# A change to a kernel

A Trainium2 kernel in raw Bass. Each change is traced through the code before it is run; then its result is given, and at the end why.

## The inputs

From the reference program:

~~~python
kernel_name = 'mk_flamingo_gated_d1_seqx_r4_7cdfb2'
~~~

The reference program's inputs, by name, type and shape:

~~~text
x: float32 [8, 512, 256]
ctx_512: float32 [8, 512, 128]
g_xattn: float32 [1]
g_ffn: float32 [1]
L0_xattn_Wq: float32 [256, 1024]
L0_xattn_Wk: float32 [128, 1024]
L0_xattn_Wv: float32 [128, 1024]
L0_xattn_Wo: float32 [1024, 256]
L0_xattn_bo: float32 [256]
L0_ffn_gate_w: float32 [8, 256]
L0_ffn_expert_w: float32 [8, 256, 256]
L0_ffn_expert_b: float32 [8, 256]
~~~

## The kernel

This version passes the check below. Parts that the changes do not touch are left out, as marked.

~~~python
import math
from contextlib import ExitStack
import concourse.bass as bass
from concourse import mybir
F32 = mybir.dt.float32
F32R = mybir.dt.float32r
F16 = mybir.dt.float16
ALU = mybir.AluOpType
ACT = mybir.ActivationFunctionType
AX = mybir.AxisListType
P = 128
BATCHES, TOKENS, DIM = 8, 512, 256
CTX, HEADS, HEAD = 128, 16, 64
INNER = HEADS * HEAD
EXPERTS = 8
TT = TOKENS // P
LC = DIM // P
PAIRS = HEADS // 2
HALVES = INNER // 512
EC = EXPERTS * DIM // 512
GROUP = 2
EPS = 1e-5
SCALE = HEAD ** -0.5
P_SHIFT = 7 * math.log(2.0)
V_RANGE = 30000.0
ROUNDS = PAIRS // GROUP
MT = TT // 2
HH = HEADS // HALVES
PRO, FIRST, LOOP, LAST, EPI = "pro", "first", "loop", "last", "epi"
def jobs_of(kind, h, t):
    jobs = []
    if h % 2 == 0 and t == 0:
        jobs.append(("k", (h + 2) // 2 % PAIRS))
    if h % 2 and t == TT - 1:
        jobs.append(("q", (h + 3) // 2 % PAIRS))
    if h % 2 and t == 2:
        jobs.append(("ot", (h - 3) // 2 % PAIRS))
    if h % 4 == 2 and t in (1, 3):
        jobs.append(("wo", (h - 6) // 4 % ROUNDS, t // 2))
    jobs += PLACED.get((h, t), [])
    absent = {FIRST: [("ot", PAIRS - 1)] + [("wo", ROUNDS - 1, j) for j in range(MT)] + EXPERT_JOBS,
              LOOP: [], LAST: NEXT_JOBS}[kind]
    return [name for name in jobs if name not in absent]
NEXT_JOBS = [("xt", 0), ("xt", 1), ("bound",), ("q", 0), ("k", 0)] + [("v", t, 0) for t in range(TT)] + [("q", 1)]
PLACED = {
    (0, 2): [("v", 0, 1)], (2, 2): [("v", 1, 1)], (4, 2): [("v", 2, 1)], (6, 2): [("v", 3, 1)],
    (4, 1): [("x2t", 0)], (4, 3): [("x2t", 1)], (5, 1): [("router",)], (6, 0): [("logits",)],
    (8, 1): [("gates",), ("expert", 0, 0)], (8, 2): [("expert", 0, 1)], (8, 3): [("bias", 0), ("bias", 1)],
    (9, 2): [("bound",)], (12, 1): [("xt", 0)], (12, 2): [("xt", 1)],
    (14, 2): [("v", 0, 0)], (15, 0): [("v", 1, 0)], (15, 1): [("v", 2, 0)], (15, 2): [("v", 3, 0)],
}
for _n in range(2, TT * EC):
    _h = 8 + _n // 2
    PLACED.setdefault((_h, (_n % 2) if _h % 2 else 3 * (_n % 2)), []).append(("expert", _n // EC, _n % EC))
SUMMED = [name for _at in sorted(PLACED) for name in PLACED[_at] if name[0] in ("bias", "expert")]
EXPERT_JOBS = [name for _at in sorted(PLACED) for name in PLACED[_at]
               if name[0] in ("x2t", "router", "logits", "gates", "bias", "expert")]
JOBS = {PRO: NEXT_JOBS, EPI: [("ot", PAIRS - 1)] + [("wo", ROUNDS - 1, j) for j in range(MT)] + EXPERT_JOBS}
for _kind in (FIRST, LOOP, LAST):
    JOBS[_kind] = [name for _h in range(HEADS) for _t in range(TT) for name in jobs_of(_kind, _h, _t)]
SPLIT = ("q", "k", "v", "xt", "ot", "x2t")
HI = {kind: [n for n in names if n[0] in SPLIT] for kind, names in JOBS.items()}
BANKS = 3
assert len(JOBS[LOOP]) % BANKS == 0
VALUES_SLOT = 2
ROW_UNIT = 3
LOGITS_AT = (6, 2)
ROUTE_SLOTS = [(6, 3), (7, 0), (7, 1), (7, 2), (7, 3), (8, 0)]
def maximum_at(kind, h, t):
    g, u = (h + 1, t + TT // 2) if t < TT // 2 else (h + 2, t - TT // 2)
    return (g, u) if g < HEADS or kind != LAST else None
def taken_in(kind, h, t):
    names = jobs_of(kind, *((h, t - 1) if t else (h - 1, TT - 1))) if (h, t) != (0, 0) else []
    return names + (jobs_of(kind, h, t) if (h, t) == (HEADS - 1, TT - 1) else [])
class Iteration:
    def __init__(self, kind, b):
        self.kind, self.b = kind, b
    def start(self, lists):
        n = {kind: len(names) for kind, names in lists.items()}
        return {PRO: 0, FIRST: n[PRO], LOOP: (self.b - 1) * n[LOOP] + (n[PRO] + n[FIRST]),
                LAST: n[PRO] + n[FIRST] + (BATCHES - 2) * n[LOOP],
                EPI: n[PRO] + n[FIRST] + (BATCHES - 2) * n[LOOP] + n[LAST]}[self.kind]
    def done(self, lists, name):
        return self.start(lists) + (lists[self.kind].index(name) + 1)
    def done_before(self, lists, name):
        before = {FIRST: PRO, LOOP: LOOP, LAST: LOOP, EPI: LAST}[self.kind]
        return self.start(lists) - (len(lists[before]) - lists[before].index(name) - 1)
    def bank(self, name):
        start = len(JOBS[PRO]) + len(JOBS[FIRST]) if self.kind == LOOP else self.start(JOBS)
        return (start + JOBS[self.kind].index(name)) % BANKS
def build(nc, x, kv_t, g_xattn, g_ffn, wq, wk, wv, wo, bo, gate_t, expert_t, expert_b, out):
# ... lines 92 to 95 left out
    with ctx:
        def sb(name, shape, dt=F32):
            return ctx.enter_context(nc.sbuf_tensor(name, shape, dt))
        def bank(name):
            return ctx.enter_context(nc.psum_tensor(name, [P, 512], F32))
        def sem(name):
            return ctx.enter_context(nc.semaphore(name))
# ... lines 103 to 126 left out
        QA = sb("QA", [P, 4, TOKENS], F32R)
        QB = sb("QB", [P, 4, TOKENS], F32R)
        KA = sb("KA", [P, 4, TOKENS], F32R)
        KB = sb("KB", [P, 4, TOKENS], F32R)
        pf = sb("pf", [P, TT, TOKENS])
        p_s = sb("p_s", [P, 2, 2, TT, TOKENS], F16)
# ... lines 133 to 140 left out
        v_div = sb("v_div", [P, 1])
        v_mul = sb("v_mul", [P, 1])
        o_mul = sb("o_mul", [P, 1])
        rden = sb("rden", [P, TT])
# ... lines 145 to 156 left out
        MX = [bank("MX0"), bank("MX1")]
        ST = [bank("ST0"), bank("ST1")]
        MB = [bank(f"MB{n}") for n in range(BANKS)]
        PV = bank("PV")
        flat = p_s[:, :, :, :, :].rearrange("p a b c d -> p (a b c d)").bitcast(F32)
        stage_q = pf[:, :, :].rearrange("p a b -> p (a b)")
        stage_k, stage_v = flat[:, 0:INNER], flat[:, INNER:2 * INNER]
        late_stage = acc[:, :, :].rearrange("p t d -> p (t d)")
        wq_in, wk_in, wv_in, small_in = sem("wq_in"), sem("wk_in"), sem("wv_in"), sem("small_in")
        late_in = sem("late_in")
        w_hi, w_lo = sem("w_hi"), sem("w_lo")
        late_hi, late_lo = sem("late_hi"), sem("late_lo")
        const_pool, const_dve = sem("const_pool"), sem("const_dve")
        tanh_done = sem("tanh_done")
        x_in, kv_in = sem("x_in"), sem("kv_in")
        x_bias = sem("x_bias")
        ln1_step, ln1_var, ln1_rstd, ln1_done = sem("ln1_step"), sem("ln1_var"), sem("ln1_rstd"), sem("ln1_done")
        ln2_step, ln2_var, ln2_rstd, ln2_done = sem("ln2_step"), sem("ln2_var"), sem("ln2_rstd"), sem("ln2_done")
        kv_hi, kv_lo = sem("kv_hi"), sem("kv_lo")
        kmax_step, kmax_done = sem("kmax_step"), sem("kmax_done")
        scale_step, scale_done, o_mul_done = sem("scale_step"), sem("scale_done"), sem("o_mul_done")
        job_ready, job_hi, job_free = sem("job_ready"), sem("job_hi"), sem("job_free")
        q_dup = [sem("q_dup0"), sem("q_dup1")]
        k_dup = [sem("k_dup0"), sem("k_dup1")]
        max_ready, max_free = sem("max_ready"), sem("max_free")
        st_ready, st_free = sem("st_ready"), sem("st_free")
        p_hi, p_lo = sem("p_hi"), sem("p_lo")
        pv_ready, den_ready, o_ready = sem("pv_ready"), sem("den_ready"), sem("o_ready")
        lg_shift, lg_exp, comb_ready = sem("lg_shift"), sem("lg_exp"), sem("comb_ready")
        gate_step, sum_step = sem("gate_step"), sem("sum_step")
        y_out = sem("y_out")
        block = ctx.enter_context(nc.Block())
        def max_count(b, h, t):
            return b * (HEADS * TT) + (h * TT + t + 1)
        def st_unit(b, h, t):
            last = isinstance(b, int) and (b, h) == (BATCHES - 1, HEADS - 1)
            return h * (TT + 1) + (t if t < ROW_UNIT or last else t + 1)
        def st_count(b, h, t):
            return b * (HEADS * (TT + 1)) + (st_unit(b, h, t) + 2)
        def st_bank(b, h, t):
            return ST[(st_unit(b, h, t) + 1) % 2]
        def row_unit(h):
            return (h - 1) * (TT + 1) + ROW_UNIT
        def row_count(b, h):
            if h == 0 and isinstance(b, int) and b == 0:
                return 1
            return b * (HEADS * (TT + 1)) + (row_unit(h) + 2)
        def row_bank(h):
            return ST[(row_unit(h) + 1) % 2]
        def half_count(b, h, j):
            return b * (HEADS * 2) + (h * 2 + j + 1)
        def head_count(b, h):
            return b * HEADS + (h + 1)
        def dup_count(b, p):
            return 16 * (b * (PAIRS // 2) + (p // 2 + 1))
# ... lines 212 to 216 left out
        def late_raw(n):
            return late_stage.rearrange("p (c n) -> p c n", c=4) if n < 2 else late_stage
        CONST_POOL = EXPERTS + 5
        CONST_DVE = 4
        def run(engine, step=None, slot=None, before=None, after=None):
            def turn(it):
                if before:
                    before(it)
                for h in range(HEADS):
                    if step:
                        step(it, h)
                    for t in range(TT if slot else 0):
                        slot(it, h, t)
                if after:
                    after(it)
            turn(Iteration(FIRST, 0))
            with engine.Fori(1, BATCHES - 1) as b:
                turn(Iteration(LOOP, b))
            turn(Iteration(LAST, BATCHES - 1))
        @block.sync
        def _(sp):
# ... lines 238 to 248 left out
            def copy(it, name):
                kind, p = name
                heads = slice(2 * (p % 2), 2 * (p % 2) + 2)
                dst, src, copied = ((QB[0:HEAD, heads, :], QA[0:HEAD, heads, :], q_dup) if kind == "q" else
                                    (KA[HEAD:P, heads, :], KA[0:HEAD, heads, :], k_dup))
                sp.wait_ge(job_hi, it.done(HI, name))
                sp.dma_start(dst.bitcast(F32), src.bitcast(F32)).then_inc(copied[p % 2], 16)
            for name in [name for name in JOBS[PRO] if name[0] in "qk"]:
                copy(Iteration(PRO, 0), name)
            def before(it):
                if it.kind != LAST:
                    sp.wait_ge(kmax_step, it.b + 1)
                    sp.wait_ge(kv_hi, it.b + 1)
                    sp.wait_ge(kv_lo, it.b + 1)
                    sp.dma_start(kvin[:, :], kv_v[:, bass.ds(it.b + 1, 1), :].rearrange("c a k -> c (a k)"))\
                      .then_inc(kv_in, 16)
            def step(it, h):
                if it.kind == FIRST and h < len(late):
                    if h:
                        sp.wait_ge(late_lo, h)
                    sp.dma_start(late_raw(h), late[h][0]).then_inc(late_in, 16)
                for t in range(TT):
                    for name in jobs_of(it.kind, h, t):
                        if name[0] in "qk":
                            copy(it, name)
                if h == 5 and it.kind != LAST:
                    sp.wait_ge(ln1_done, it.b + 1)
                    sp.wait_ge(x_bias, it.b + 1)
                    sp.dma_start(xin[:, :, :], x_v[:, bass.ds(it.b * TT + TT, TT), :]).then_inc(x_in, 16)
            def after(it):
                if it.kind != FIRST:
                    store(it)
            def store(it):
                m = it.b - 1
                sp.wait_ge(job_free, it.done(JOBS, SUMMED[-1]) + BANKS)
                sp.dma_start(out_v[:, bass.ds(m * TT, TT), :], acc[:, :, :]).then_inc(y_out, 16)
            run(sp, step, before=before, after=after)
            store(Iteration(EPI, BATCHES))
            sp.wait_ge(y_out, 16 * BATCHES + 16)
        @block.gpsimd
        def _(pool):
            pool.memset(ident[:, :], 0.0).then_inc(const_pool, 1)
            for e in range(EXPERTS):
                pool.memset(order[:, e:e + 1], float(EXPERTS - e)).then_inc(const_pool, 1)
            pool.memset(minus_half[:, :], -0.5).then_inc(const_pool, 1)
            pool.memset(v_s[:, 0, :, :, HEAD:HEAD + 1], 1.0).then_inc(const_pool, 1)
            pool.memset(v_s[:, 1, :, :, HEAD:HEAD + 1], 0.0).then_inc(const_pool, 1)
            pool.wait_ge(const_pool, EXPERTS + 4)
            pool.affine_select(out=ident[:, :], in_=ident[:, :], compare_op=ALU.not_equal, fill=1.0, base=0,
                               pattern=[[-1, P]], channel_multiplier=1).then_inc(const_pool, 1)
            def power(n, var, rstd_done):
                pool.wait_ge(var, n)
                pool.tensor_tensor(rstd[:, :], ve[:, :], minus_half[:, :], ALU.pow).then_inc(rstd_done, 1)
            power(1, ln1_var, ln1_rstd)
            def step(it, h):
                for j in range(2):
                    pool.wait_ge(p_hi, half_count(it.b, h, j))
                    pool.tensor_tensor(p_s[:, h % 2, 1, 2 * j:2 * j + 2, :], pf[:, 2 * j:2 * j + 2, :],
                                       p_s[:, h % 2, 0, 2 * j:2 * j + 2, :], ALU.subtract).then_inc(p_lo, 1)
                    if (h, j) == (3, 0) and it.kind != FIRST:
                        power(it.b, ln2_var, ln2_rstd)
                if it.kind == FIRST and h < len(late):
                    pool.wait_ge(late_hi, h + 1)
                    pool.tensor_tensor(late[h][2], late_raw(h), late[h][1].bitcast(F32), ALU.subtract)\
                        .then_inc(late_lo, 1)
                if h == 3:
                    pool.wait_ge(x_in, 16 * it.b + 16)
                    if it.kind == FIRST:
                        pool.wait_ge(const_dve, CONST_DVE)
                    else:
                        pool.wait_ge(job_free, it.done(JOBS, ("wo", ROUNDS - 1, MT - 1)) + BANKS)
                    pool.tensor_tensor(x2[:, :, :], xin[:, :, :],
                                       bo_t[:, :].unsqueeze(1).broadcast_to([P, TT, DIM]), ALU.add)\
                        .then_inc(x_bias, 1)
                if h == 10 and it.kind != LAST:
                    power(it.b + 2, ln1_var, ln1_rstd)
            run(pool, step)
            power(BATCHES, ln2_var, ln2_rstd)
        @block.scalar
        def _(act):
            act.wait_ge(kv_in, 16)
            act.activation(kv_s[:, 0, :], kvin[:, :], ACT.Copy).then_inc(kv_hi, 1)
            act.wait_ge(wq_in, 16)
            act.activation(wq_s[:, 0, :, :], stage_q.rearrange("p (c n) -> p c n", c=LC), ACT.Copy).then_inc(w_hi, 1)
            act.wait_ge(wk_in, 16)
            act.activation(wk_s[:, 0, :], stage_k, ACT.Copy).then_inc(w_hi, 1)
            act.wait_ge(wv_in, 16)
            act.activation(wv_s[:, 0, :], stage_v, ACT.Copy).then_inc(w_hi, 1)
            act.wait_ge(small_in, 5 * 16)
            act.activation(gt_s[:, 0, :, :], gt_f[:, :, :], ACT.Copy).then_inc(w_hi, 1)
            act.activation(tg[:, :], gates[:, :], ACT.Tanh).then_inc(tanh_done, 1)
            def take_hi(it, name):
                act.wait_ge(job_ready, it.done(JOBS, name))
                m = MB[it.bank(name)]
                kind = name[0]
                if kind in ("q", "k"):
                    dst, s = (QA if kind == "q" else KA), 2 * (name[1] % 2)
                    act.activation(dst[0:HEAD, s, :], m[0:HEAD, :], ACT.Copy)
                    last = act.activation(dst[0:HEAD, s + 1, :], m[HEAD:P, :], ACT.Copy)
                elif kind == "xt":
                    last = act.activation(xt_s[:, 0, name[1], :], m[:, :], ACT.Copy)
                elif kind == "x2t":
                    last = act.activation(x2t_s[:, 0, name[1], :], m[:, :], ACT.Copy)
                elif kind == "ot":
                    last = act.activation(ot_s[:, 0, name[1] % GROUP, :], m[:, :], ACT.Copy)
                else:
                    _, t, g = name
                    act.wait_ge(scale_done, it.b + 1 if g or it.kind == PRO else it.b + 2)
                    last = act.activation(v_s[:, 0, t, g * HH:(g + 1) * HH, 0:HEAD],
                                          m[:, :].rearrange("p (h d) -> p h d", d=HEAD), ACT.Copy,
                                          scale=v_mul[:, 0:1])
                last.then_inc(job_hi, 1)
            def take_row(b, h):
                act.wait_ge(st_ready, row_count(b, h))
                act.activation(QB[HEAD:HEAD + 1, h % 4, :], row_bank(h)[HEAD:HEAD + 1, :], ACT.Copy)\
                   .then_inc(st_free, 1)
            pro = Iteration(PRO, 0)
            for name in HI[PRO]:
                take_hi(pro, name)
            take_row(0, 0)
            def slot(it, h, t):
                b, kind = it.b, it.kind
                if (h, t) == (HEADS - 3, 0) and kind != LAST:
                    act.wait_ge(kv_in, 16 * b + 32)
                    act.wait_ge(job_ready, it.done(JOBS, ("k", PAIRS - 1)))
                    act.activation(kv_s[:, 0, :], kvin[:, :], ACT.Copy).then_inc(kv_hi, 1)
                if t == ROW_UNIT and (h + 1 < HEADS or kind != LAST):
                    take_row(b, h + 1)
                act.wait_ge(st_ready, st_count(b, h, t))
                if t % 2 == 0:
                    act.wait_ge(p_lo, half_count(b, h - 1, t // 2) + 2)
                act.activation(pf[:, t, :], st_bank(b, h, t)[:, :], ACT.Exp, bias=P_SHIFT, scale=SCALE)\
                   .then_inc(st_free, 1)
                for name in taken_in(kind, h, t):
                    if name[0] in SPLIT:
                        take_hi(it, name)
                if kind != FIRST and (h, t) == LOGITS_AT:
                    logit_exp(b - 1)
                if t % 2 == 1:
                    act.wait_ge(st_free, st_count(b, h, t) + 2)
                    if t == 1:
                        act.wait_ge(pv_ready, head_count(b, h - 2) + 2)
                    act.activation(p_s[:, h % 2, 0, t - 1:t + 1, :], pf[:, t - 1:t + 1, :], ACT.Copy)\
                       .then_inc(p_hi, 1)
                if kind == FIRST and t == TT - 1 and h < len(late):
                    act.wait_ge(late_in, 16 * (h + 1))
                    act.activation(late[h][1], late_raw(h), ACT.Copy).then_inc(late_hi, 1)
            def logit_exp(m):
                act.wait_ge(lg_shift, m + 1)
                act.activation(prob[:, :, :], logit[:, :, :], ACT.Exp).then_inc(lg_exp, 1)
            run(act, slot=slot)
            for name in HI[EPI]:
                take_hi(Iteration(EPI, BATCHES), name)
            logit_exp(BATCHES - 1)
        @block.vector
        def _(dve):
            dve.memset(ones[:, :], 1.0).then_inc(job_free, BANKS)
            dve.memset(rden[:, :], 0.0).then_inc(max_free, 2)
            dve.memset(r1[:, :], 0.0).then_inc(st_free, 2)
            dve.memset(r2[:, :], 0.0).then_inc(p_lo, 2)
            dve.memset(ve[:, :], 0.0).then_inc(pv_ready, 2)
            dve.memset(rstd[:, :], 0.0).then_inc(o_ready, 1)
            dve.memset(p2[:, :, :], 0.0).then_inc(y_out, 16)
            dve.memset(KB[HEAD:HEAD + 1, :, :].bitcast(F32), 1.0).then_inc(const_dve, 1)
            def statistics(src, n, count, var):
                for t in range(TT):
                    last = dve.bn_stats(stats[:, t, :], src[:, t, :])
                last.then_inc(n, 1)
                dve.wait_ge(n, count)
                dve.memset(ve[:, :], 0.0)
                for t in range(TT):
                    last = dve.bn_aggr(mv[:, t, :], stats[:, t, :])
                last.then_inc(n, 1)
                dve.wait_ge(n, count + 1)
                dve.tensor_scalar(ve[:, :], mv[:, :, 1], EPS, None, ALU.add).then_inc(var, 1)
            def apply(src, rstd_done, count, done):
                dve.wait_ge(rstd_done, count)
                for t in range(TT):
                    last = dve.tensor_scalar(xn[:, t, :], src[:, t, :], mv[:, t, 0:1], rstd[:, t:t + 1],
                                             ALU.subtract, ALU.mult)
                last.then_inc(done, 1)
            def bound(b):
                dve.wait_ge(kv_in, 16 * b + 16)
                dve.tensor_reduce(kmax[:, 0:1], kvin[:, :], AX.X, ALU.max, apply_absolute_value=True)\
                   .then_inc(kmax_step, 1)
                dve.wait_ge(kmax_step, b + 1)
                dve.tensor_tensor(kmax[:, 1:2], kmax[:, 0:1], wv_max[:, :], ALU.mult).then_inc(kmax_done, 1)
            def scale(b, m):
                dve.tensor_scalar(v_div[:, :], m[:, 0:1], 1.0 / V_RANGE, 1e-30, ALU.mult, ALU.max)\
                   .then_inc(scale_step, 1)
                dve.wait_ge(scale_step, b + 1)
                dve.reciprocal(v_mul[:, :], v_div[:, :]).then_inc(scale_done, 1)
                dve.wait_ge(scale_done, b + 1)
            def context_lo(b):
                dve.wait_ge(kv_hi, b + 1)
                dve.tensor_tensor(kv_s[:, 1, :], kvin[:, :], kv_s[:, 0, :].bitcast(F32), ALU.subtract)\
                   .then_inc(kv_lo, 1)
            def take(it, name):
                m = MB[it.bank(name)]
                kind = name[0]
                if kind not in SPLIT:
                    dve.wait_ge(job_ready, it.done(JOBS, name))
                if kind == "wo":
                    _, r, j = name
                    if r == 0 and j == 0:
                        dve.wait_ge(x_bias, it.b + 1)
                    if r == ROUNDS - 1 and j == 0:
                        dve.wait_ge(late_lo, len(late))
                        dve.wait_ge(y_out, 16 * it.b)
                    dst = acc if r == ROUNDS - 1 else x2
                    last = dve.scalar_tensor_tensor(dst[:, 2 * j:2 * j + 2, :], m[:, :].rearrange("p (a n) -> p a n", a=2),
                                                    tg[:, 0:1], x2[:, 2 * j:2 * j + 2, :], ALU.mult, ALU.add)
                elif kind == "bound":
                    b = 0 if it.kind == PRO else it.b + 1
                    scale(b, m)
                    last = dve.tensor_copy(rden[:, 0:1], v_mul[:, :])
                elif kind in ("router", "gates"):
                    last = dve.tensor_copy(comb_t, m[0:EXPERTS, :])
                elif kind == "logits":
                    last = dve.tensor_copy(m1[:, :, :], m[:, 0:TT * EXPERTS].rearrange("p (t e) -> p t e", t=TT))
                elif kind == "bias":
                    j = name[1]
                    dve.wait_ge(job_free, it.done(JOBS, SUMMED[SUMMED.index(name) - 1]) + BANKS)
                    last = dve.tensor_tensor(acc[:, 2 * j:2 * j + 2, :], m[:, :].rearrange("p (a n) -> p a n", a=2),
                                             acc[:, 2 * j:2 * j + 2, :], ALU.add)
                elif kind == "expert":
                    _, t, e = name
                    if (t, e) == (0, 0):
                        dve.wait_ge(comb_ready, it.b)
                    else:
                        dve.wait_ge(job_free, it.done(JOBS, SUMMED[SUMMED.index(name) - 1]) + BANKS)
                    for i in range(2):
                        last = dve.scalar_tensor_tensor(acc[:, t, :], m[:, DIM * i:DIM * (i + 1)],
                                                        comb[:, t, 2 * e + i:2 * e + i + 1], acc[:, t, :],
                                                        ALU.mult, ALU.add)
                        if i == 0:
                            last.then_inc(sum_step, 1)
                            dve.wait_ge(sum_step, (it.b - 1) * (TT * EC) + (t * EC + e + 1))
                if kind not in SPLIT:
                    last.then_inc(job_free, 1)
                    return
                dve.wait_ge(job_hi, it.done(HI, name))
                if kind == "q":
                    s = 2 * (name[1] % 2)
                    for i in range(2):
                        last = dve.tensor_tensor(QA[HEAD:P, s + i, :], m[HEAD * i:HEAD * i + HEAD, :],
                                                 QA[0:HEAD, s + i, :].bitcast(F32), ALU.subtract)
                elif kind == "k":
                    s = 2 * (name[1] % 2)
                    for i in range(2):
# ... lines 499 to 506 left out
                elif kind == "ot":
                    s = name[1] % GROUP
                    last = dve.tensor_tensor(ot_s[:, 1, s, :], m[:, :], ot_s[:, 0, s, :].bitcast(F32), ALU.subtract)
                else:
                    _, t, g = name
                    last = dve.scalar_tensor_tensor(v_s[:, 1, t, g * HH:(g + 1) * HH, 0:HEAD],
                                                    m[:, :].rearrange("p (h d) -> p h d", d=HEAD), v_mul[:, 0:1],
                                                    v_s[:, 0, t, g * HH:(g + 1) * HH, 0:HEAD],
                                                    ALU.mult, ALU.subtract)
                last.then_inc(job_free, 1)
            def maximum(b, h, t):
                dve.wait_ge(max_ready, max_count(b, h, t))
                dve.tensor_reduce(nmax[:, h % 2, t:t + 1], MX[t % 2][:, :], AX.X, ALU.max, negate=True)\
                   .then_inc(max_free, 1)
            def normalise(b, h):
                heads = PV[:, 0:TT * (HEAD + 1)].rearrange("p (t d) -> p t d", t=TT)
                dve.wait_ge(pv_ready, head_count(b, h) + 2)
                dve.reciprocal(rden[:, :], heads[:, :, HEAD]).then_inc(den_ready, 1)
                dve.wait_ge(den_ready, head_count(b, h))
                side, col = h % HEADS // 2 % 2, HEAD * (h % 2)
                dve.scalar_tensor_tensor(o_n[:, side, :, col:col + HEAD], heads[:, :, 0:HEAD], o_mul[:, 0:1],
                                         rden[:, :].unsqueeze(2).broadcast_to([P, TT, HEAD]),
                                         ALU.mult, ALU.mult).then_inc(o_ready, 1)
            dve.wait_ge(x_in, 16)
            statistics(xin, ln1_step, 1, ln1_var)
# ... lines 532 to 539 left out
            dve.tensor_tensor(wv_s[:, 1, :], stage_v, wv_s[:, 0, :].bitcast(F32), ALU.subtract).then_inc(w_lo, 1)
            dve.tensor_reduce(wv_max[:, :], stage_v, AX.X, ALU.max, apply_absolute_value=True).then_inc(const_dve, 1)
            dve.wait_ge(const_dve, 2)
            bound(0)
# ... lines 544 to 548 left out
            dve.wait_ge(tanh_done, 1)
            dve.tensor_scalar(bo_t[:, :], bo_t[:, :], tg[:, 0:1], None, ALU.mult).then_inc(const_dve, 1)
            pro = Iteration(PRO, 0)
            for n, name in enumerate(JOBS[PRO]):
                take(pro, name)
                if name == ("k", 0):
# ... lines 555 to 557 left out
                maximum(0, 1, t)
            def outputs_scale(b):
                dve.wait_ge(scale_done, b + 1)
                dve.tensor_copy(o_mul[:, :], v_div[:, :]).then_inc(o_mul_done, 1)
                dve.wait_ge(o_mul_done, b + 1)
            def slot(it, h, t):
                b, kind = it.b, it.kind
                taken = taken_in(kind, h, t)
                first_split = min([n for n, name in enumerate(taken) if name[0] in SPLIT], default=len(taken))
                if t == VALUES_SLOT + 1 and (h >= 1 or kind != FIRST):
                    if h == 1:
                        outputs_scale(b)
                    normalise(b, h - 1)
                for name in taken[:first_split]:
                    take(it, name)
                if maximum_at(kind, h, t):
                    maximum(b, *maximum_at(kind, h, t))
                for name in taken[first_split:]:
                    take(it, name)
                if ("logits",) in taken:
                    route(it, 0)
                if kind != FIRST:
                    if (h, t) in ROUTE_SLOTS:
                        route(it, 1 + ROUTE_SLOTS.index((h, t)))
                    if (h, t) == (3, 0):
                        dve.wait_ge(job_free, it.done(JOBS, ("wo", ROUNDS - 1, MT - 1)) + BANKS)
                        second_norm(b - 1)
                    if (h, t) == (3, 3):
                        apply(acc, ln2_rstd, b, ln2_done)
                if kind != LAST:
                    if (h, t) == (8, 3):
                        bound(b + 1)
                    if (h, t) == (10, 1):
                        dve.wait_ge(x_in, 16 * b + 32)
# ... lines 592 to 596 left out
            def second_norm(m):
                statistics(acc, ln2_step, 2 * m + 1, ln2_var)
            GATE_STEPS = 17
            def over(v):
                return v[:, :].unsqueeze(2).broadcast_to([P, TT, EXPERTS])
            def route(it, part):
                m = it.b - 1
                n = [(0, 1, 4, 7, 10, 13, 16)[part]]
                def then(ins):
                    n[0] += 1
                    ins.then_inc(gate_step, 1)
                    dve.wait_ge(gate_step, m * GATE_STEPS + n[0])
                def candidates(src):
                    then(dve.tensor_reduce(r1[:, :], src[:, :, :], AX.X, ALU.max))
                    then(dve.tensor_tensor(w1[:, :, :], src[:, :, :], over(r1), ALU.is_equal))
                    then(dve.tensor_tensor(w1[:, :, :], w1[:, :, :],
                                           order[:, :].unsqueeze(1).broadcast_to([P, TT, EXPERTS]), ALU.mult))
                def first(mask):
                    then(dve.tensor_reduce(r1[:, :], w1[:, :, :], AX.X, ALU.max))
                    then(dve.tensor_tensor(mask[:, :, :], w1[:, :, :], over(r1), ALU.is_equal))
                if part == 0:
                    dve.wait_ge(job_free, it.done(JOBS, ("logits",)) + BANKS)
                    then(dve.tensor_reduce(r1[:, :], m1[:, :, :], AX.X, ALU.max, negate=True))
                    dve.tensor_tensor(logit[:, :, :], m1[:, :, :], over(r1), ALU.add).then_inc(lg_shift, 1)
                elif part == 1:
                    dve.wait_ge(lg_exp, m + 1)
                    then(dve.tensor_reduce(r1[:, :], prob[:, :, :], AX.X, ALU.add))
                    then(dve.reciprocal(r2[:, :], r1[:, :]))
                    then(dve.tensor_tensor(prob[:, :, :], prob[:, :, :], over(r2), ALU.mult))
                elif part == 2:
                    candidates(prob)
                elif part == 3:
                    first(m1)
                    then(dve.scalar_tensor_tensor(p2[:, :, :], m1[:, :, :], -2.0, prob[:, :, :], ALU.mult, ALU.add))
                elif part == 4:
                    candidates(p2)
                elif part == 5:
                    first(m2)
                    then(dve.tensor_tensor(m2[:, :, :], m1[:, :, :], m2[:, :, :], ALU.add))
                else:
                    then(dve.tensor_tensor(m2[:, :, :], prob[:, :, :], m2[:, :, :], ALU.mult))
                    assert n[0] == GATE_STEPS
                    dve.tensor_scalar(comb[:, :, :], m2[:, :, :], tg[:, 1:2], None, ALU.mult).then_inc(comb_ready, 1)
            run(dve, slot=slot)
            epi = Iteration(EPI, BATCHES)
            normalise(BATCHES - 1, HEADS - 1)
            for name in JOBS[EPI]:
                take(epi, name)
                if name == ("wo", ROUNDS - 1, MT - 1):
                    dve.wait_ge(job_free, epi.done(JOBS, name) + BANKS)
                    second_norm(BATCHES - 1)
                    apply(acc, ln2_rstd, BATCHES, ln2_done)
                if name == ("logits",):
                    for part in range(1 + len(ROUTE_SLOTS)):
                        route(epi, part)
        @block.tensor
        def _(pe):
            def parts(dst, terms):
                n = 3 * len(terms)
                k = 0
                for (s_hi, s_lo), (m_hi, m_lo) in terms:
                    for s, m in ((s_hi, m_hi), (s_hi, m_lo), (s_lo, m_hi)):
                        last = pe.matmul(dst, s, m, start=(k == 0), stop=(k == n - 1))
                        k += 1
                return last
            def tile(t):
                return slice(t * P, (t + 1) * P)
            def turned(bank_, src):
                for t in range(TT):
                    last = pe.transpose(bank_[:, tile(t)], src(t), ident[:, :])
                return last
            def produce(it, name):
# ... lines 669 to 671 left out
                if kind == "xt":
                    pe.wait_ge(ln1_done, it.b + 1 if it.kind == PRO else it.b + 2)
                elif kind == "ot":
                    p = name[1]
                    if p == PAIRS - 1:
                        pe.wait_ge(o_ready, head_count(it.b, -1) + 1)
                    else:
                        pe.wait_ge(o_ready, head_count(it.b, 2 * p + 1) + 1)
                elif kind == "wo":
                    pe.wait_ge(job_free, it.done(JOBS, ("ot", name[1] * GROUP + GROUP - 1)) + BANKS)
                    if it.kind == FIRST:
                        pe.wait_ge(late_lo, 2)
                elif kind == "k" and it.kind != PRO and name[1] == 0:
                    pe.wait_ge(kv_lo, it.b + 2)
                elif kind == "bound":
                    pe.wait_ge(kmax_done, 1 if it.kind == PRO else it.b + 2)
                elif kind == "x2t":
                    pe.wait_ge(ln2_done, it.b)
                elif kind in ("router", "logits"):
                    before = {"router": ("x2t", LC - 1), "logits": ("router",)}[kind]
                    pe.wait_ge(job_free, it.done(JOBS, before) + BANKS)
                elif kind == "gates":
                    pe.wait_ge(comb_ready, it.b)
                elif kind == "bias" and name[1] == 0:
                    pe.wait_ge(job_free, it.done(JOBS, ("gates",)) + BANKS)
                elif kind == "q" and it.kind != PRO and name[1] == 0:
                    pe.wait_ge(job_free, it.done(JOBS, ("xt", LC - 1)) + BANKS)
                pe.wait_ge(job_free, n)
                if kind == "xt":
                    c = name[1]
# ... lines 702 to 748 left out
            def maximum(b, h, t):
                s = h % 4
                pe.wait_ge(max_free, max_count(b, h, t))
                pe.matmul(MX[t % 2][:, :], QA[0:HEAD, s, tile(t)], KA[0:HEAD, s, :], start=True, stop=True)\
                  .then_inc(max_ready, 1)
            def row(b, h):
                pe.wait_ge(max_free, max_count(b, h, TT - 1) + 2)
                pe.wait_ge(st_free, row_count(b, h))
                for t in range(TT):
                    last = pe.matmul(row_bank(h)[:, tile(t)], nmax[:, h % 2, t:t + 1].broadcast_to([P, P]),
                                     ident_r[:, :], start=True, stop=True)
                last.then_inc(st_ready, 1)
            def scores(b, h, t):
                s = h % 4
                pe.wait_ge(st_free, st_count(b, h, t))
                pe.matmul(st_bank(b, h, t)[:, :], KA[:, s, tile(t)], QA[:, s, :], start=True, stop=False)
                pe.matmul(st_bank(b, h, t)[:, :], KB[0:HEAD + 1, s, tile(t)], QB[0:HEAD + 1, s, :],
                          start=False, stop=True).then_inc(st_ready, 1)
            def values(b, h):
                pe.wait_ge(p_lo, half_count(b, h, 1) + 2)
                pe.wait_ge(o_ready, head_count(b, h))
                for t in range(TT):
                    for k in range(TT):
                        for n, (i, j) in enumerate(((0, 0), (0, 1), (1, 0))):
                            last = pe.matmul(PV[:, t * (HEAD + 1):(t + 1) * (HEAD + 1)],
                                             p_s[:, h % 2, i, k, tile(t)], v_s[:, j, k, h % HEADS, :],
                                             start=(k == 0 and n == 0), stop=(k == TT - 1 and n == 2))
                last.then_inc(pv_ready, 1)
            pe.wait_ge(const_pool, EXPERTS + 5)
            pro = Iteration(PRO, 0)
            for name in JOBS[PRO]:
                if name == ("q", 0):
                    pe.wait_ge(w_lo, 2)
                    pe.wait_ge(job_free, pro.done(JOBS, ("xt", LC - 1)) + BANKS)
                    pe.wait_ge(kv_lo, 1)
                if name == ("v", 0, 0):
                    pe.wait_ge(w_lo, 3)
                    pe.wait_ge(job_hi, pro.done(HI, ("k", 0)))
                    for t in range(TT):
                        maximum(0, 0, t)
                produce(pro, name)
            pe.wait_ge(job_hi, pro.done(HI, ("k", 0)))
            for t in range(TT // 2):
                maximum(0, 1, t)
            pe.wait_ge(const_dve, 3)
            row(0, 0)
            def slot(it, h, t):
                b, kind = it.b, it.kind
                p, ahead = h // 2, (h + 2) // 2 % PAIRS
                if h % 2 == 0 and t == 0:
                    pe.wait_ge(job_free, (it.done if p else it.done_before)(JOBS, ("k", p)) + BANKS)
                    pe.wait_ge(q_dup[p % 2], dup_count(b, p))
                    pe.wait_ge(k_dup[p % 2], dup_count(b, p))
                if h % 2 == 0 and t == TT // 2 and maximum_at(kind, h, t):
                    pe.wait_ge(job_hi, it.done(HI, ("k", ahead)))
                if t == 0:
                    pe.wait_ge(st_free, row_count(b, h) + 2)
                scores(b, h, t)
                if maximum_at(kind, h, t):
                    maximum(b, *maximum_at(kind, h, t))
                if t == VALUES_SLOT:
                    if h >= 1 or kind != FIRST:
                        values(b, h - 1)
                for name in jobs_of(kind, h, t):
                    produce(it, name)
                if t == ROW_UNIT - 1 and (h + 1 < HEADS or kind != LAST):
                    row(b, h + 1)
            run(pe, slot=slot)
            epi = Iteration(EPI, BATCHES)
            values(BATCHES - 1, HEADS - 1)
            for name in JOBS[EPI]:
                produce(epi, name)
def kernel(x, ctx_512, g_xattn, g_ffn, L0_xattn_Wq, L0_xattn_Wk, L0_xattn_Wv, L0_xattn_Wo, L0_xattn_bo,
           L0_ffn_gate_w, L0_ffn_expert_w, L0_ffn_expert_b):
    import numpy as np
    import concourse.bacc as bacc
    from concourse.bass_utils import run_bass_kernel_spmd
    nc = bacc.Bacc("TRN2", target_bir_lowering=False, num_devices=1)
    ins = {
        "x": x,
        "kv_t": np.asarray(ctx_512).transpose(0, 2, 1),
        "g_xattn": g_xattn,
        "g_ffn": g_ffn,
        "wq": L0_xattn_Wq, "wk": L0_xattn_Wk, "wv": L0_xattn_Wv, "wo": L0_xattn_Wo, "bo": L0_xattn_bo,
        "gate_t": np.asarray(L0_ffn_gate_w).T,
        "expert_t": np.asarray(L0_ffn_expert_w).transpose(2, 0, 1).reshape(DIM, EXPERTS * DIM),
        "expert_b": L0_ffn_expert_b,
    }
    ins = {n: np.ascontiguousarray(a) for n, a in ins.items()}
    aps = {n: nc.dram_tensor(n, a.shape, mybir.dt.from_np(a.dtype), kind="ExternalInput").ap()
           for n, a in ins.items()}
    out = nc.dram_tensor("out", (BATCHES, TOKENS, DIM), F32, kind="ExternalOutput").ap()
    build(nc, out=out, **aps)
    r = run_bass_kernel_spmd(nc, [ins], core_ids=[0])
    return r.results[0]["out"]
~~~

## The check

Each version is built for the chip and then run in the instruction-level simulator with its race detector on. The run must end, and the outputs must be finite and agree with the reference within bounds. A version can fail by a data race, a semaphore race, a deadlock, NaN or inf, wrong values, a read of memory that it has not written, or a refusal by the build. The simulator fills memory that was never written with NaN and refuses most reads of bytes that still belong to an earlier tile.

## Change 1, to the kernel above

~~~diff
--- before.py
+++ after.py
@@ -43,7 +43,7 @@
     return [name for name in jobs if name not in absent]
 NEXT_JOBS = [("xt", 0), ("xt", 1), ("bound",), ("q", 0), ("k", 0)] + [("v", t, 0) for t in range(TT)] + [("q", 1)]
 PLACED = {
-    (0, 2): [("v", 0, 1)], (2, 2): [("v", 1, 1)], (4, 2): [("v", 2, 1)], (6, 2): [("v", 3, 1)],
+    (0, 3): [("v", 0, 1)], (2, 2): [("v", 1, 1)], (4, 2): [("v", 2, 1)], (6, 2): [("v", 3, 1)],
     (4, 1): [("x2t", 0)], (4, 3): [("x2t", 1)], (5, 1): [("router",)], (6, 0): [("logits",)],
     (8, 1): [("gates",), ("expert", 0, 0)], (8, 2): [("expert", 0, 1)], (8, 3): [("bias", 0), ("bias", 1)],
     (9, 2): [("bound",)], (12, 1): [("xt", 0)], (12, 2): [("xt", 1)],
@@ -62,7 +62,7 @@
 HI = {kind: [n for n in names if n[0] in SPLIT] for kind, names in JOBS.items()}
 BANKS = 3
 assert len(JOBS[LOOP]) % BANKS == 0
-VALUES_SLOT = 2
+VALUES_SLOTS = (2, 3)
 ROW_UNIT = 3
 LOGITS_AT = (6, 2)
 ROUTE_SLOTS = [(6, 3), (7, 0), (7, 1), (7, 2), (7, 3), (8, 0)]
@@ -302,7 +302,7 @@
             power(1, ln1_var, ln1_rstd)
             def step(it, h):
                 for j in range(2):
-                    pool.wait_ge(p_hi, half_count(it.b, h, j))
+                    pool.wait_ge(p_hi, max_count(it.b, h, 2 * j + 1))
                     pool.tensor_tensor(p_s[:, h % 2, 1, 2 * j:2 * j + 2, :], pf[:, 2 * j:2 * j + 2, :],
                                        p_s[:, h % 2, 0, 2 * j:2 * j + 2, :], ALU.subtract).then_inc(p_lo, 1)
                     if (h, j) == (3, 0) and it.kind != FIRST:
@@ -379,24 +379,28 @@
                     act.wait_ge(p_lo, half_count(b, h - 1, t // 2) + 2)
                 act.activation(pf[:, t, :], st_bank(b, h, t)[:, :], ACT.Exp, bias=P_SHIFT, scale=SCALE)\
                    .then_inc(st_free, 1)
+                if t:
+                    probabilities(b, h, t - 1)
+                elif h or kind != FIRST:
+                    probabilities(b, h - 1, TT - 1)
                 for name in taken_in(kind, h, t):
                     if name[0] in SPLIT:
                         take_hi(it, name)
                 if kind != FIRST and (h, t) == LOGITS_AT:
                     logit_exp(b - 1)
-                if t % 2 == 1:
-                    act.wait_ge(st_free, st_count(b, h, t) + 2)
-                    if t == 1:
-                        act.wait_ge(pv_ready, head_count(b, h - 2) + 2)
-                    act.activation(p_s[:, h % 2, 0, t - 1:t + 1, :], pf[:, t - 1:t + 1, :], ACT.Copy)\
-                       .then_inc(p_hi, 1)
                 if kind == FIRST and t == TT - 1 and h < len(late):
                     act.wait_ge(late_in, 16 * (h + 1))
                     act.activation(late[h][1], late_raw(h), ACT.Copy).then_inc(late_hi, 1)
+            def probabilities(b, h, t):
+                act.wait_ge(st_free, st_count(b, h, t) + 2)
+                if t == 0:
+                    act.wait_ge(pv_ready, head_count(b, h - 2) + 2)
+                act.activation(p_s[:, h % 2, 0, t, :], pf[:, t, :], ACT.Copy).then_inc(p_hi, 1)
             def logit_exp(m):
                 act.wait_ge(lg_shift, m + 1)
                 act.activation(prob[:, :, :], logit[:, :, :], ACT.Exp).then_inc(lg_exp, 1)
             run(act, slot=slot)
+            probabilities(BATCHES - 1, HEADS - 1, TT - 1)
             for name in HI[EPI]:
                 take_hi(Iteration(EPI, BATCHES), name)
             logit_exp(BATCHES - 1)
@@ -564,10 +568,10 @@
                 b, kind = it.b, it.kind
                 taken = taken_in(kind, h, t)
                 first_split = min([n for n, name in enumerate(taken) if name[0] in SPLIT], default=len(taken))
-                if t == VALUES_SLOT + 1 and (h >= 1 or kind != FIRST):
-                    if h == 1:
+                if t == 0 and (h >= 2 or kind != FIRST):
+                    if h == 2:
                         outputs_scale(b)
-                    normalise(b, h - 1)
+                    normalise(b, h - 2)
                 for name in taken[:first_split]:
                     take(it, name)
                 if maximum_at(kind, h, t):
@@ -639,6 +643,7 @@
                     dve.tensor_scalar(comb[:, :, :], m2[:, :, :], tg[:, 1:2], None, ALU.mult).then_inc(comb_ready, 1)
             run(dve, slot=slot)
             epi = Iteration(EPI, BATCHES)
+            normalise(BATCHES - 1, HEADS - 2)
             normalise(BATCHES - 1, HEADS - 1)
             for name in JOBS[EPI]:
                 take(epi, name)
@@ -764,16 +769,18 @@
                 pe.matmul(st_bank(b, h, t)[:, :], KA[:, s, tile(t)], QA[:, s, :], start=True, stop=False)
                 pe.matmul(st_bank(b, h, t)[:, :], KB[0:HEAD + 1, s, tile(t)], QB[0:HEAD + 1, s, :],
                           start=False, stop=True).then_inc(st_ready, 1)
-            def values(b, h):
-                pe.wait_ge(p_lo, half_count(b, h, 1) + 2)
-                pe.wait_ge(o_ready, head_count(b, h))
-                for t in range(TT):
+            def values(b, h, half):
+                if half == 0:
+                    pe.wait_ge(p_lo, half_count(b, h, 1) + 2)
+                    pe.wait_ge(o_ready, head_count(b, h))
+                for t in range(half * TT // 2, (half + 1) * TT // 2):
                     for k in range(TT):
                         for n, (i, j) in enumerate(((0, 0), (0, 1), (1, 0))):
                             last = pe.matmul(PV[:, t * (HEAD + 1):(t + 1) * (HEAD + 1)],
                                              p_s[:, h % 2, i, k, tile(t)], v_s[:, j, k, h % HEADS, :],
                                              start=(k == 0 and n == 0), stop=(k == TT - 1 and n == 2))
-                last.then_inc(pv_ready, 1)
+                if half:
+                    last.then_inc(pv_ready, 1)
             pe.wait_ge(const_pool, EXPERTS + 5)
             pro = Iteration(PRO, 0)
             for name in JOBS[PRO]:
@@ -806,16 +813,16 @@
                 scores(b, h, t)
                 if maximum_at(kind, h, t):
                     maximum(b, *maximum_at(kind, h, t))
-                if t == VALUES_SLOT:
-                    if h >= 1 or kind != FIRST:
-                        values(b, h - 1)
+                if t in VALUES_SLOTS and (h or kind != FIRST):
+                    values(b, h - 1, VALUES_SLOTS.index(t))
                 for name in jobs_of(kind, h, t):
                     produce(it, name)
                 if t == ROW_UNIT - 1 and (h + 1 < HEADS or kind != LAST):
                     row(b, h + 1)
             run(pe, slot=slot)
             epi = Iteration(EPI, BATCHES)
-            values(BATCHES - 1, HEADS - 1)
+            for half in (0, 1):
+                values(BATCHES - 1, HEADS - 1, half)
             for name in JOBS[EPI]:
                 produce(epi, name)
 def kernel(x, ctx_512, g_xattn, g_ffn, L0_xattn_Wq, L0_xattn_Wk, L0_xattn_Wv, L0_xattn_Wo, L0_xattn_bo,
~~~

### Trace

1. The hunks, in order.
- `PLACED`: job `("v",0,1)` moves from slot (0,2) to (0,3). It touches the job lists, the MB banks and v_s.
- `VALUES_SLOT` becomes `VALUES_SLOTS = (2, 3)`.
- Pool: the p_hi target becomes `max_count(it.b, h, 2*j+1)`.
- ACT: the fp16 copy pf→p_s becomes per tile, one slot late, in `probabilities`. One more call follows `run`. It touches p_hi, st_free and pv_ready.
- DVE: `normalise` moves from (h,3) for h-1 to (h,0) for h-2, and `outputs_scale` moves to h == 2. There is an extra epilogue call. PV, rden, o_mul, o_n and o_ready are touched.
- PE: `values` is split into halves in slots 2 and 3, and pv_ready is incremented after the second.

2. Job order. Slot (0,0) holds k(1), (0,1) to (0,3) hold nothing else in any kind, and the next job is ("ot",7) at (1,2). So v(0,0,1) keeps its index in JOBS and HI, and all `done` counts and banks stay. The list length is unchanged, so the assertion modulo 3 holds.

3. p_hi counts. ACT adds 1 per tile, 4 per head, 64 per batch. For b=0, h=0, Pool waits 2 then 4; for b=1, h=5: 64+20+2=86 and 88; for b=7, h=15: 510 and 512. These are exactly the increments of tiles 1 and 3. Only ACT increments p_hi, in order, so each wait has a unique meeting increment.

4. The st_free wait in `probabilities`. After the exp of a unit, st_free is st_count+2: (0,0,0) has count 2, the initial 2 plus row plus exp gives 4. Does h = -1 give the right number? `st_unit(b,-1,3)` = -5+4 = -1, so the count is 80b+1. Head 15, tile 3 of b-1 gives 80(b-1)+79+2 = 80b+1. They are equal. Final call: unit 78, count 560+80=640, wait 642. The total is 2+512+128=642, so it is met. `(b,h)==(7,15)` is true there because BATCHES-1 is an int. The pf read therefore follows the completed exp.

5. pf reuse. `exp(h,0)` waits p_lo for half 0 of h-1. That needs p_hi of tile (h-1,1), issued by ACT in slot (h-1,2), which is earlier. `exp(h,2)` waits for half 1 of h-1. That needs tile (h-1,3), copied in ACT slot (h,0), also earlier. Does exp(h,0) spoil pf[:,3] before its late copy? It writes pf[:,0] only, and exp(h,3) follows the half 1 wait. No cycle and no overwrite.

6. p_s reuse. The copy of (h,0) waits `head_count(b,h-2)+2` on pv_ready and runs in ACT slot (h,1). pv_ready for h-2 is now raised after half 1 in PE slot (h-1,3). ACT at that point has already consumed scores(h,1), which PE issued after (h-1,3), so it cannot block. Pool's low part is ordered behind the same wait through p_hi. For h=-1 the slot is -1%2=1, equal to 15%2. At b=0 the targets for h=0,1 are 1 and 2, met by the initial 2. The first p_s write still overlays stage_k. It follows exp(0,1), whose scores PE issues after w_lo 2 and 3, so those staging reads are done. The stage_v maximum precedes bound(0), whose kmax_done gates the bound job by `pe.wait_ge(kmax_done, 1 ...)`.

7. PE `values(h-1,0)` at (h,2) waits p_lo of half (h-1,1). Is this a cycle? That increment needs ACT slot (h,0), which needs scores(h,0), issued before. It also waits o_ready `head_count(b,h-1)` = 16b+h. normalise(h-2) brings o_ready to 1+16b+(h-1) = 16b+h, in DVE slot (h,0). That one waits pv_ready from PE (h-1,3). DVE has by then completed maximum(h,3) at slot (h-1,1), which PE's row(h) at (h-1,2) and maximum(h+1,1) at (h-1,3) need. Closed for steady state. At b=0, h=1 o_ready must be 1, the initial value; at h=2 it must be 2, from normalise(0) at (2,0).

8. The split in PSUM. Each t is a complete group over 65 columns with its own start and stop, and groups are never interleaved. The Trainium skill's PSUM page says a start clears bits over the whole bank and not data, so finished columns survive and later ones overwrite. Scores, maxima, row and produce run between halves on ST, MX and MB banks (produce is partly left out); on PE, PV is used by values alone in the printed lines. Half 1 has no wait but follows half 0's waits in program order. DVE reads PV only after pv_ready, raised on the last matmul; that page says PE matmuls complete in order.

9. v_s. values(b,-1) now reads heads 8..15 in slots (0,2) and (0,3). Could v(0,0,1) overwrite head 15? Its matmuls come in (0,3) after half 1, ACT waits job_ready, and DVE waits job_hi. The move supplies exactly this order. Group 0 jobs at (14,2) onward touch heads 0..7, last read for head 7 at (8,3). Head 8 is first read at (9,2), after v(3,1) of (6,2).

10. ot jobs and o_n. ("ot",p) at (2p+3,2) waits for normalise(2p+1), now in DVE slot (2p+3,0). For ("ot",7) at (1,2) of the next batch the target is 16b+1, raised by normalise(b,-1) in slot (1,0). Overwriting: normalise(2p) follows pv_ready of values at (2p+1,3), after ot(p-2) at (2p-1,2) on PE. Both close.

11. o_mul. Slots (0,0) and (1,0) normalise heads 14 and 15 of b-1 with the old o_mul; (2,0) copies v_div for b, then head 0 uses it. v_div changes only at (9,3). In FIRST, head 0 is first normalised at h=2, so o_mul is written first. rden: each next reciprocal follows a pv_ready that needed the previous o_ready. The bound job's copy at (9,3) is on the same DVE queue, with normalise(7) at (9,0) and normalise(8) at (10,0).

12. Pool runs later now. At h=3, j=0, power(ln2) needs ACT (3,2), while DVE waits for it at (3,3). ACT (3,2) needs scores(3,2); PE before it needs maximum(4,1), taken by DVE at (2,3). No cycle. At h=10 Pool's power(ln1) waits for ACT (11,0). DVE's apply of ln1 is left out; its statistics follow the x_in wait in slot (10,1). PE up to scores(11,0) needs maximum(11,3), taken at (10,1), and job frees of (10,0), also taken at (10,1), so any later slot is safe. late: ACT (h,3) waits late_in for h, needing late_lo of h-1, after ACT (h,0). Fine.

13. Epilogue. DVE ends `run` with normalise(13) at (15,0), then does 14 and 15. PE values(15,0) needs o_ready 128 = 1+127, given by head 14, whose pv_ready came at (15,3). It also needs p_lo after ACT's extra call, which precedes the HI[EPI] waits. Both halves run before produce.

14. Weighing. Every new count agrees at first, middle and last trips, and each new wait looks backward in slot order. The riskiest new access is the half 1 read of v_s head 15 in (0,3), closed by moving `("v", 0, 1)` to `(0, 3)` behind it. The remaining doubt lies in the left-out apply slot and produce lines. The forecast is a pass.

Verdict before the run: it passes the check (chance of passing: 93 in 100).

### Result

The version failed with a data race.

~~~text
RaceCondition: Single-core race (core 0)
WRITE(rden) without proper synchronization with prior op WRITE(rden) which is DVE instruction #143, but this WRITE is only synchronized with DVE instructions through #142.
Prior Instruction I-2528 : DVE TensorCopy wait:S[scale_done]>=2 out=[dt.float32@rden_set:[[4, 128], [1, 1]]] in=[dt.float32@v_mul_set:[[1, 128], [1, 1]]]  update:S[job_free]++1
Current Instruction I-2530 : DVE Reciprocal wait:S[pv_ready]>=11 out=[dt.float32@rden_set:[[4, 128], [1, 4]]] in=[dt.float32@PV_set+64:[[512, 128], [65, 4]]]  update:S[den_ready]++1
~~~

## Trying a fix

The prior op is the "bound" job's `last = dve.tensor_copy(rden[:, 0:1], v_mul[:, :])`; its `scale_done>=2` places it at b=0, slot (9,3). The current op is the reciprocal of `normalise(0, 8)`: head_count 9 plus 2 gives `pv_ready>=11`. Change 1 moved it to (10,0). PE raises that pv_ready in (9,3), before any wait that counts the copy's job_free. Formerly the next reciprocal was `normalise(9)` at (10,3), behind values(9) in PE (10,2); PE then most likely had waited for the copy, through the bank reuse of ("wo",1,0) at (10,1). Step 11 leaned on the common DVE queue, which does not by itself show the copy complete when the reciprocal issues. A repair can supply a wait on the copy's own increment. Placing it behind that increment covers both kinds of trip that run the job and keeps the later normalisation. The other consecutive rden writes have den_ready waits.

~~~diff
--- before.py
+++ after.py
@@ -491,4 +491,6 @@
                 if kind not in SPLIT:
                     last.then_inc(job_free, 1)
+                    if kind == "bound":
+                        dve.wait_ge(job_free, it.done(JOBS, name) + BANKS)
                     return
                 dve.wait_ge(job_hi, it.done(HI, name))
~~~

DVE alone raises job_free, once per job in list order after the initial BANKS, so the target equals the copy's own increment and cannot deadlock. The prologue target is 3 + 3, likewise met. Later increments are ordered after the wait. The reciprocal of head 8 then follows the finished copy in the first and loop trips. No buffer or count changes. The remaining risk is a second race that this one hid in later batches, where head 14 and 15 use the old o_mul. Chance of passing: 86 in 100.

The patched version passed the check.

The run confirms that waiting for the copy's own `job_free` increment closes the race; no chip run was made. It cures the fault and keeps the later normalisation, giving up whatever DVE could start behind the copy. "The other consecutive rden writes have den_ready waits" is false: `dve.memset(rden[:, :], 0.0).then_inc(max_free, 2)` precedes the prologue copy. The wait on `const_dve` at 2 in the DVE prologue, raised by later DVE instructions, stands between those two. The protection before the change, which the try calls most likely, rests on the left-out lines that set `n`, so it is inferred. The wait could also stand before the reciprocal in `normalise`.

## Why change 1 failed

In this checker a later DVE write of the same bytes needs a wait, direct or through another engine, or an explicit drain, that covers the earlier write's completion, even when both stand in the DVE queue. Before the change, a full head's values work and a bank turn, likely with such a wait, lay between the two writes.

Chip harm is unclear. The Trainium skill's VectorE page says that the DRAIN does not make a same-engine read after a write safe. The pair here is two writes, and no chip run was made.

The trace in hindsight. Step 11 reached the exact pair and closed it wrongly: "The bound job's copy at (9,3) is on the same DVE queue, with normalise(7) at (9,0) and normalise(8) at (10,0)". It took queue order as proof that the earlier write was complete. The printed code waits after almost every dependent DVE step, for example `dve.wait_ge(den_ready, head_count(b, h))`. That showed that the queue alone was not being relied on.

Listing the waits between the copy and the next reciprocal would have exposed the gap. Step 11's other argument, that each reciprocal follows a `pv_ready` that needed the previous `o_ready`, orders reciprocals among themselves and says nothing of the copy.

Step 2 has a slip without effect: in FIRST `("ot", 7)` is absent, so the next job is `("q", 2)` at (1, 3). Step 9 has another: `values(b, -1)` reads only head 15, through `v_s[:, j, k, h % HEADS, :]`, not heads 8 to 15; the order it argues for still holds. The p_hi and st_free counts of steps 3 and 4 recount correctly.

To carry over. When a change moves a DVE instruction to sit beside another that writes the same buffer, dummy writes included, find the semaphore wait or explicit drain that covers the earlier write's completion. In this checker, place in the DVE queue did not count as that wait.
